# A change to a kernel

A Trainium2 kernel in Tile for eight cores. Each change is traced through the code before it is run; then its result is given, and at the end why.

## The inputs

From the reference program:

~~~python
kernel_name = 'mk_flamingo_gated_d2_seqx_r4_c39691'
~~~

The reference program's inputs, by name, type and shape, before any split over the cores:

~~~text
x: bfloat16 [2, 512, 1024]
ctx_4096: bfloat16 [2, 1024, 1024]
g_xattn: bfloat16 [2]
g_ffn: bfloat16 [2]
L0_xattn_x1_scale: bfloat16 [1]
L0_xattn_x1_zp: bfloat16 [1]
L0_xattn_x2_scale: bfloat16 [1]
L0_xattn_x2_zp: bfloat16 [1]
L0_ffn_W_org: bfloat16 [1024, 1024]
L0_ffn_lora_down: bfloat16 [8, 1024, 64]
L0_ffn_lora_up: bfloat16 [8, 64, 1024]
L0_ffn_lora_keys: bfloat16 [8, 128]
L0_ffn_Wq: bfloat16 [128, 1024]
L1_xattn_Wq: bfloat16 [1024, 1024]
L1_xattn_Wk: bfloat16 [1024, 256]
L1_xattn_Wv: bfloat16 [1024, 256]
L1_xattn_Wo: bfloat16 [1024, 1024]
L1_ffn_gate_w: bfloat16 [1025, 3]
L1_ffn_gate_b: bfloat16 [3]
L1_ffn_w1: bfloat16 [3, 1024, 1024]
L1_ffn_b1: bfloat16 [3, 1024]
L1_ffn_w2: bfloat16 [3, 1024, 1024]
L1_ffn_b2: bfloat16 [3, 1024]
~~~

## The kernel

This version passes the check below. Parts that the changes do not touch are left out, as marked.

~~~python
import contextlib
import math
import numpy as np
import concourse.bass as bass
import concourse.tile as tile
from concourse import mybir
from concourse.libnrt import PhysicalAddress, get_dma_mask_from_physical, logical_to_physical_core_id
from concourse.kernels.custom_comms import subchip_allgather
from concourse.kernels.custom_comms.operand import DstId, remote_transfer
F32 = mybir.dt.float32
BF = mybir.dt.bfloat16
U8 = mybir.dt.uint8
I32 = mybir.dt.int32
AF = mybir.ActivationFunctionType
ALU = mybir.AluOpType
AX = mybir.AxisListType
PSUM = bass.MemoryType.PSUM
GROUPS = [list(range(8))]
N_ARMS = subchip_allgather.NODE * (1 if subchip_allgather.plan(4, 0) == subchip_allgather.plan(4, 1) else 4)
D = 1024
KT = 8
HD = 32
VL = int(512 * 0.3)
SHIFT = 72.0
SUM_LO = 1e-33
SUM_HI = 1e35
CH = 256
IN_FLIGHT = 4
def to_rank0(lg, node):
    src, dst = (logical_to_physical_core_id(c, node, trn_type="TRN2") for c in (lg, lg - lg % 8))
    return dst, get_dma_mask_from_physical(src, dst)
def input_shard_spec():
    return {
        "x": ("core_a", ("core_b", "hbm"), None),
        "ctx_4096": ("core_a", None, None),
        "L0_ffn_W_org": (("core_a", "core_b", "hbm"), None),
    }
def kernel(tc, ins, outs):
    nc = tc.nc
    out = outs[0]
    S, V, A, P, T = nc.sync, nc.vector, nc.scalar, nc.gpsimd, nc.tensor
# ... lines 42 to 52 left out
    ENG = mybir.EngineType
    with contextlib.ExitStack() as es:
        cp = es.enter_context(tc.tile_pool(name="cp", bufs=1))
        xp = es.enter_context(tc.tile_pool(name="xp", bufs=2))
        sp = es.enter_context(tc.tile_pool(name="sp", bufs=2))
        ap_ = es.enter_context(tc.tile_pool(name="attn", bufs=2))
        p1 = es.enter_context(tc.tile_pool(name="p1", bufs=2, space=PSUM))
        phase = contextlib.ExitStack()
        gp = phase.enter_context(tc.tile_pool(name="pa", bufs=6, space=PSUM))
        def bank(name, shape=(128, 512), dtype=F32):
            return gp.tile(list(shape), dtype, name=name, tag="g")
# ... lines 64 to 67 left out
        slots = [cp.tile([128, KT * D], BF, name=f"slot{i}") if i not in (4, 5, 6) else None for i in range(8)]
        w2all = cp.tile([128, 3, KT * D], BF, name="w2all")
        for i in range(3):
            slots[4 + i] = w2all[:, i]
        def wide(i):
            return slots[i][:, :].rearrange("p (k n) -> p k n", k=KT)
        def ld(dst, src, gate=True):
            d = S.dma_start(out=dst, in_=src)
            if gate:
                if len(flight) >= IN_FLIGHT:
                    tc.add_manual_dep(
                        d.ins, flight[-IN_FLIGHT].ins.name,
                        mybir.DependencyInfo(mybir.DependencyClass.Sync, mybir.DependencyReason.DATA),
                        reason="bounded loads in flight")
                flight.append(d)
            return d
        def after(later, earlier, reason):
            tc.add_manual_dep(later.ins, earlier.ins.name,
                              mybir.DependencyInfo(mybir.DependencyClass.Sync, mybir.DependencyReason.DATA), reason=reason)
        def load_w(slot, ap, interleaved, step=2):
            t = wide(slot)
            if interleaved:
                v = ap.rearrange("(n p k) c -> p n k c", n=2, k=4)
                for n in range(2):
                    for k in range(0, 4, step):
                        ld(t[:, 4 * n + k:4 * n + k + step, :], v[:, n, k:k + step])
            else:
                v = ap.rearrange("(k p) c -> p k c", p=128)
                for k in range(0, KT, 2):
                    ld(t[:, k:k + 2, :], v[:, k:k + 2])
            return t
        early = slots[0]
# ... lines 100 to 112 left out
        sc_bf = cp.tile([128, 8], BF, name="sc_bf")
        x_bf = cp.tile([128, D], BF, name="x_bf")
        def ld_scale(eng, i, nm):
            eng.dma_start(out=sc_bf[:, 4 + i:5 + i], in_=ins[nm][None, :].to_broadcast([128, 1]))
        ld(x_bf[:], ins["x"][0])
        ld_scale(A, 2, "L0_xattn_x2_scale")
        ld_scale(A, 3, "L0_xattn_x2_zp")
        ld_scale(A, 0, "L0_xattn_x1_scale")
        ident = cp.tile([128, 128], BF, name="ident")
        P.dma_start(out=ident[:], in_=ident_d[:, :])
        ld_scale(P, 1, "L0_xattn_x1_zp")
        for i, nm in enumerate(("g_xattn", "g_ffn")):
            P.dma_start(out=sc_bf[:, 2 * i:2 * i + 2], in_=ins[nm][None, :].to_broadcast([128, 2]))
        tabs = cp.tile([128, 18], F32, name="tabs")
        same_b, first_b, vtm = tabs[:, 0:8], tabs[:, 8:16], tabs[:, 16:18]
        cv = ins["ctx_4096"][0].rearrange("(k p) n -> p k n", p=128)
        for k in range(KT):
            if k == KT - 1:
                ld(wo_raw[:], ins["L0_ffn_W_org"][:, :])
            ld(craw[:, k, :], cv[:, k])
        for a, nm in enumerate(("L1_xattn_Wk", "L1_xattn_Wv")):
            for k in range(0, KT, 4):
                ld(wkv[:, a, k:k + 4], ins[nm].rearrange("(k p) n -> p k n", p=128)[:, k:k + 4])
        identf = cp.tile([128, 128], F32, name="identf")
        lkeys = cp.tile([8, 128], BF, name="lkeys")
        ld(lkeys[:], ins["L0_ffn_lora_keys"][:, :], gate=False)
        ld(lwq[:], ins["L0_ffn_Wq"][:, :])
        ld(identf[:], ident_d[:, :])
        wTall = slots[4].rearrange("p (r f) -> p r f", r=8)
        lora = slots[5].rearrange("p (a k n) -> p a k n", a=2, k=KT)
        ldv = ins["L0_ffn_lora_down"].rearrange("e (n p k) r -> p n e (k r)", n=2, k=4)
        ldn = lora[:, 0].rearrange("p k n -> p (k n)").rearrange("p (n e k r) -> p n e k r", n=2, e=8, k=4)
        for n in range(2):
            for e in range(0, 8, 4):
                ld(ldn[:, n, e:e + 4].rearrange("p e k r -> p e (k r)"), ldv[:, n, e:e + 4])
        lupv = ins["L0_ffn_lora_up"].rearrange("e r n -> (e r) n").rearrange("(j p) n -> p j n", p=128)
        lup = lora[:, 1].rearrange("p k n -> p (k n)").rearrange("p (j n) -> p j n", j=4)
        for j in range(4):
            ld(lup[:, j], lupv[:, j])
        wq = load_w(6, ins["L1_xattn_Wq"], True, 1)
        gw_bf = cp.tile([128, KT, 3], BF, name="gw_bf")
        ld(gw_bf[:].rearrange("p (n k) c -> p n (k c)", n=2),
           ins["L1_ffn_gate_w"][0:D, :].rearrange("(n p k) c -> p n (k c)", n=2, k=4), gate=False)
        gwl = cp.tile([128, 6], BF, name="gwl")
        ld(gwl[:, 0:3], ins["L1_ffn_gate_w"][D:D + 1, :].to_broadcast([128, 3]), gate=False)
        ld(gwl[:, 3:6], ins["L1_ffn_gate_b"][None, :].to_broadcast([128, 3]), gate=False)
        b1r = cp.tile([24, 128], BF, name="b1r")
        ld(b1r[:], ins["L1_ffn_b1"].rearrange("e (k p) -> (e k) p", p=128), gate=False)
        K2 = [cp.tile([128, D], BF, name=f"K2_{u}") for u in range(4)]
        V2 = cp.tile([128, KT, 8, HD + 1], BF, name="V2")
        m4z = [cp.tile([128, 4, 128], BF, name=f"m4z{u}") for u in range(4)]
        Q2 = [cp.tile([128, 4, 128], BF, name=f"Q2_{u}") for u in range(4)]
        Qm = [cp.tile([128, 4, 128], BF, name=f"Qm_{u}") for u in range(4)]
        ones_bf = cp.tile([128, 128], BF, name="ones_bf")
        ones_f = cp.tile([128, 128], F32, name="ones_f")
        eps = cp.tile([128, 1], F32, name="eps")
        pay = cp.tile([8, 2, 8], F32, name="pay")
# ... lines 170 to 173 left out
        e_f = cp.tile([128, 4], F32, name="e_f")
# ... lines 175 to 182 left out
        kvs = cp.tile([128, 4, 1024], BF, name="kvs")
        plall = cp.tile([8, 8, 8], F32, name="plall")
        early_cc = contextlib.ExitStack()
        cc = early_cc.enter_context(tc.collective(
            replica_groups=GROUPS, shared_outs=[wTall, kvs[:, :, 0:256], kvs[:, :, 256:1024], plall[:]], sems=4, stream="early"))
        sem_w, sem_kv, sem_kv2, sem_s = cc.sems
        warm = bank("warm")
        def keep_warm(n):
            for _ in range(n):
                T.matmul(warm[:], lhsT=ones_bf[:], rhs=m4z[0][:].rearrange("p j q -> p (j q)"), start=True, stop=True)
        keep_warm(13)
        def halves(t):
            return [t[:, 0:512], t[:, 512:D]]
        def bn(src, st, i):
            V.bn_stats(st[:, i, :], src[i])
        def stats_end(st):
            mv = sp.tile([128, 2], F32, name="mv")
            V.bn_aggr(mv[:], st[:])
            rstd = sp.tile([128, 1], F32, name="rstd")
            A.activation(rstd[:], mv[:, 1:2], AF.Abs_reciprocal_sqrt, bias=eps[:])
            nm = sp.tile([128, 1], F32, name="nm")
            V.tensor_scalar(nm[:], mv[:, 0:1], -1.0, None, ALU.mult)
            return mv, rstd, nm
        def neg_mean(mv, rstd):
            nmr = sp.tile([128, 1], F32, name="nmr")
            V.tensor_scalar(nmr[:], mv[:, 0:1], rstd[:], -1.0, ALU.mult, ALU.mult)
            return nmr
        def normalise(src, mv, rstd, nm, h, nmr):
            (v, v0, v1), (a, a0, a1) = src
            A.activation(nmr, nm[:], AF.Copy, scale=rstd[:])
            V.tensor_scalar(h[:, v0:v1], v, mv[:, 0:1], rstd[:], ALU.subtract, ALU.mult)
            return A.activation(h[:, a0:a1], a, AF.Identity, scale=rstd[:], bias=nmr)
        def banks(ps):
            return (ps[0], 0, 512), (ps[1], 512, D)
        def keep(ps):
            xt = xp.tile([128, D], F32, name="xres")
            for n in range(2):
                A.copy(xt[:, n * 512:(n + 1) * 512], ps[n])
            return xt
        def stir(t, n):
            if t is None:
                t = p1.tile([128, 512], F32, name="stir", tag="b1")
            for _ in range(n):
                T.matmul(t[:, 320:448], lhsT=ones_bf[:], rhs=ident[:], start=True, stop=True)
        def s_logits():
            pl = p1.tile([1, 8], F32, name="pl", tag="b1")
            for k in range(KT):
                T.matmul(pl[:], lhsT=hs[:, k:k + 1], rhs=Gm[:, k, :], start=k == 0, stop=k == KT - 1)
            V.tensor_copy(pay[0:1, 0, :], pl[:])
        def transpose_h(h, scale=None, between=None):
            hT = xp.tile([128, KT, 128], BF, name="hT")
            for n in range(2):
                pt = bank("pt", (128, 4, 128), BF)
                for k in range(4):
                    T.transpose(pt[:, k, :], h[:, n * 512 + k:(n + 1) * 512:4], ident[:])
                dst = hT[:, 4 * n:4 * n + 4, :]
                if n == 1 and between is not None:
                    between()
                if n == 0:
                    V.tensor_copy(dst, pt[:]) if scale is None else V.tensor_scalar(dst, pt[:], scale, None, ALU.mult)
                else:
                    A.copy(dst, pt[:]) if scale is None else A.activation(dst, pt[:], AF.Copy, scale=scale)
            return hT
        st = sp.tile([128, 2, 6], F32, name="st")
        bn(halves(x_bf), st, 0)
        bn(halves(x_bf), st, 1)
        sc = cp.tile([128, 8], F32, name="sc")
        rs = cp.tile([128, 2], F32, name="rs")
        V.tensor_copy(sc[:, 6:8], sc_bf[:, 6:8])
        V.reciprocal(rs[:, 1:2], sc[:, 6:7])
        def quant(k, eng):
            if eng is A:
                A.activation(q2u[:, k, :], craw[:, k, :], AF.Identity, scale=rs[:, 1:2], bias=sc[:, 7:8])
            else:
                P.tensor_scalar(q2u[:, k, :], craw[:, k, :], rs[:, 1:2], sc[:, 7:8], ALU.mult, ALU.add)
        def center(k):
            V.tensor_scalar(q2[:, k, :], q2u[:, k, :], sc[:, 7:8], None, ALU.subtract)
# ... lines 260 to 265 left out
        qa = sp.tile([128, 2], F32, name="qa")
        V.tensor_scalar(qa[:, 0:1], rstd[:], rs[:, 0:1], None, ALU.mult)
        V.tensor_scalar(qa[:, 1:2], nmr[:], rs[:, 0:1], sc[:, 5:6], ALU.mult, ALU.add)
        V.tensor_scalar(q1u[:], x_bf[:], qa[:, 0:1], qa[:, 1:2], ALU.mult, ALU.add)
        V.tensor_scalar(q1b[:], q1u[:], sc[:, 5:6], None, ALU.subtract)
        q1T = xp.tile([128, KT, 128], BF, name="hT")
        keep_warm(4)
        pts = []
        for n in range(2):
            pts.append(bank("pt", (128, 4, 128), BF))
            for k in range(4):
                T.transpose(pts[n][:, k, :], q1b[:, n * 512 + k * 128:n * 512 + (k + 1) * 128], ident[:])
        keep_warm(2)
        quant(2, A)
# ... lines 280 to 288 left out
        tg = cp.tile([128, 4], F32, name="tg")
        g2 = cp.tile([128, 2, 4], F32, name="g2")
# ... lines 291 to 297 left out
        def g1(k):
            for n in range(2):
                T.matmul(ps_a[n], lhsT=q1T[:, k, :], rhs=q2[:, k, n * 512:(n + 1) * 512],
                         start=k == 0, stop=k == KT - 1)
        def own_keys(t):
            pt = p1.tile([128, KT, 128], BF, name="pt", tag="b1")
            for k in range(KT):
                T.transpose(pt[:, k, :], craw[:, bass.ds(kk + t, 1), k * 128:(k + 1) * 128].rearrange("p a n -> p (a n)"), ident[:])
            A.copy(cT[:, :, t * 128:(t + 1) * 128], pt[:])
# ... lines 307 to 309 left out
        pt = p1.tile([128, KT, 128], BF, name="pt", tag="b1")
# ... lines 311 to 327 left out
        c1 = cp.tile([128, 1], F32, name="c1")
        V.tensor_scalar(c1[:], tg[:, 0:1], sc[:, 4:5], sc[:, 6:7], ALU.mult, ALU.mult)
        x1 = xp.tile([128, D], F32, name="xres")
        st = sp.tile([128, 2, 6], F32, name="st")
# ... lines 332 to 336 left out
        x1h = cp.tile([128, 2, D], BF, name="x1h")
# ... lines 338 to 340 left out
        pk = p1.tile([128, 8], BF, name="pk", tag="b1")
        T.transpose(pk[:], lkeys[:], ident[0:8, 0:8])
        kT = cp.tile([128, 8], BF, name="kT")
        A.copy(kT[:], pk[:])
        ps_kv = [bank("ps_kv") for _ in range(2)]
        def own_k(g):
            for k in range(KT):
                T.matmul(ps_kv[0][:, g * 256:(g + 1) * 256], lhsT=wkv[:, 0, k, g * 128:(g + 1) * 128],
                         rhs=cT[:, k, :], start=k == 0, stop=k == KT - 1)
        def own_v(t):
            for k in range(KT):
                T.matmul(ps_kv[1][:, t * 256:(t + 1) * 256], lhsT=cT[:, k, t * 128:(t + 1) * 128],
                         rhs=wkv[:, 1, k, :], start=k == 0, stop=k == KT - 1)
        own_k(0)
        pg = p1.tile([128, KT, 8], F32, name="pg", tag="b1")
# ... lines 356 to 362 left out
        nmr = sp.tile([128, 1], F32, name="nmr")
        h1 = xp.tile([128, D], BF, name="h")
        normalise(((x1[:, 0:768], 0, 768), (x1[:, 768:D], 768, D)), mv, rstd, nm, h1, nmr[:])
        Gm = cp.tile([128, KT, 8], F32, name="Gm")
        A.activation(Gm[:], pg[:], AF.Copy, scale=1.0 / (512.0 * math.sqrt(128.0)))
        phs = p1.tile([128, KT], F32, name="phs", tag="b1")
# ... lines 369 to 372 left out
        hs = sp.tile([128, KT], F32, name="hs")
# ... lines 374 to 379 left out
        P.dma_start(out=tabs[:], in_=tab_d[bass.ds(pidg * 128, 128), :])
# ... lines 381 to 387 left out
        wqp = wide(7)
        def permute_q(k, eng):
            for g in range(2):
                eng.tensor_copy(
                    wqp[:, k, g * 512:(g + 1) * 512].rearrange("p (j l d) -> p j l d", j=4, l=4),
                    wq[:, k, g * 512:(g + 1) * 512].rearrange("p (l j d) -> p j l d", j=4, l=4),
                )
# ... lines 395 to 401 left out
        for j in (0, 2, 1, 3):
            if j == 0:
                pc = p1.tile([128, 64], F32, name="pc", tag="b1")
# ... lines 405 to 410 left out
        lg = sp.tile([128, 8, 8], F32, name="lg")
        V.tensor_tensor(lg[:], pc[:].rearrange("p (r e) -> p e r", e=8), same_b[:, None, :].to_broadcast([128, 8, 8]), ALU.mult)
        ls = sp.tile([128, 8], F32, name="ls")
        V.reduce_sum(ls[:], lg[:], axis=AX.X)
        nmx = sp.tile([128, 1], F32, name="nmx")
        V.tensor_reduce(nmx[:], ls[:], AX.X, ALU.max, negate=True)
        ce = sp.tile([128, 8], F32, name="ce")
        cs = sp.tile([128, 1], F32, name="cs")
        A.activation(ce[:], ls[:], AF.Exp, bias=nmx[:], accum_out=cs[:])
        cr = sp.tile([128, 1], F32, name="cr")
        V.reciprocal(cr[:], cs[:])
        cf = sp.tile([128, 4], F32, name="cf")
# ... lines 423 to 425 left out
        hlT = cp.tile([128, 4, 128], BF, name="hlT")
# ... lines 427 to 431 left out
        for n in range(2):
            for j in range(4):
                T.matmul(ps_b[n], lhsT=hlT[:, j, :], rhs=lup[:, j, n * 512:(n + 1) * 512],
                         start=False, stop=j == 3)
        def put_k(u, cpy):
            g, a = u // 2, u % 2
            for i in range(2):
                cpy(K2[u][64 * i:64 * i + HD, :].rearrange("p (r c) -> p r c", r=4),
                    kvs[64 * i + 32 * a:64 * i + 32 * a + HD, :, g * 256:(g + 1) * 256])
        def put_v(r4, cpy):
            cpy(V2[:, 2 * r4:2 * r4 + 2].rearrange("p t v c -> p (t v) c")[:, :, 0:HD],
                kvs[:, r4, 512:1024].rearrange("p (x d) -> p x d", d=HD))
        for k in range(4):
            permute_q(k, P)
        st = sp.tile([128, 2, 6], F32, name="st")
# ... lines 447 to 451 left out
        nmr = sp.tile([128, 1], F32, name="nmr")
        h2 = xp.tile([128, D], BF, name="h")
# ... lines 454 to 456 left out
        def exchange(sem, c0, c1):
            for arm in tc.SwitchCoreId([mybir.EngineType.Pool], n=N_ARMS):
                me = subchip_allgather.plan(4, arm.node_id_4 & 1)[arm.pa.phys]
                cc.remote_dma_fused([
                    remote_transfer(
                        dst_ids=[DstId(rid=PhysicalAddress.from_phys(w.dst).rid, pnc=PhysicalAddress.from_phys(w.dst).pnc)],
                        dma_engine_mask=w.engines, remote_sem=sem.sem, src=kvo[:, c0:c1], dst=kvs[:, me.rank, c0:c1])
                    for w in me.writes])
        A.copy(kvo[:, 0:256], ps_kv[0][:, 0:256])
# ... lines 466 to 470 left out
        exchange(sem_kv2, 256, 1024)
        cc.wait_inc(sem_kv, 16, acquire=[kvs[:, :, 0:256]])
        cc.wait_inc(sem_kv2, 16, acquire=[kvs[:, :, 256:1024]])
        early_cc.close()
        permute_q(6, V)
# ... lines 476 to 482 left out
        loaded = len(flight)
        wo = load_w(0, ins["L1_xattn_Wo"], False)
        after(flight[loaded], last, "Wo behind K")
        w1 = [load_w(1 + e, ins["L1_ffn_w1"][e], True) for e in range(3)]
        w2 = [load_w(4 + e, ins["L1_ffn_w2"][e], False) for e in range(2)]
        x2 = keep(ps_b)
        x2h = x1h
        def PT(i):
            return wide(7)[:, i % 4].rearrange("p (i c) -> p i c", i=2)
        P.tensor_copy(x2h[:, 0], x2[:])
        P.tensor_tensor(x2h[:, 1], x2[:], x2h[:, 0], ALU.subtract)
        def q_part(pq, g, k0, k1):
            for k in range(k0, k1):
                for j in range(4):
                    T.matmul(pq[:, j, :], lhsT=wqp[:, k, g * 512 + j * 128:g * 512 + (j + 1) * 128], rhs=h2T[:, k, :],
                             start=k + j == 0, stop=k + j == KT + 2)
        def q_out(pq, g, xs=(0, 1)):
            for x in xs:
                for i in range(2):
                    dst, src = Q2[2 * g + x][64 * i:64 * i + 32], pq[64 * i + 32 * x:64 * i + 32 * x + 32]
                    A.activation(dst, src, AF.Copy, scale=HD ** -0.5)
        pq = [p1.tile([128, 4, 128], F32, name="pq", tag="b1") for _ in range(2)]
        q_part(pq[0], 0, 0, KT)
# ... lines 506 to 509 left out
        p2 = phase.enter_context(tc.tile_pool(name="p2", bufs=2, space=PSUM, reuse_waits="tile"))
        pm = phase.enter_context(tc.tile_pool(name="pm", bufs=2, space=PSUM, reuse_waits="tile"))
        nms = [cp.tile([128, 4, 2], F32, name=f"nm{u}") for u in range(4)]
        sums = cp.tile([128, 4, 8], F32, name="sums")
        def row_max(u, h, wide_ps=False):
            if wide_ps:
                pw = p2.tile([128, 2, 2, 256], F32, name="psmw", tag="b2")
                ps = [pw[:, i] for i in range(2)]
            else:
                ps = [pm.tile([128, 2, 256], F32, name="psm", tag="m1")[:] for _ in range(2)]
            for x in range(2):
                for i in range(2):
                    T.matmul(ps[i][:, x, :], lhsT=Q2[u][64 * i:64 * i + 64, 2 * h + x, :],
                             rhs=K2[u][64 * i:64 * i + 64].rearrange("p (r c) -> p r c", r=4)[:, :, 0:64],
                             start=True, stop=True)
            for i in range(2):
                V.tensor_reduce(nms[u][:, 2 * h:2 * h + 2, i:i + 1], ps[i], AX.X, ALU.max, negate=True)
        def put_max_rows(u, shift):
            V.tensor_scalar(m4z[u][:, :, 32:128:64], nms[u][:], shift, None, ALU.add)
        def put_max(u):
            pt = p1.tile([128, 4, 128], F32, name="ptm", tag="b1")
            for j in range(4):
                T.matmul(pt[:, j, :], lhsT=m4z[u][:, j, :], rhs=ident[:], start=True, stop=True)
            V.tensor_tensor(Qm[u][:], pt[:], Q2[u][:], ALU.add)
        korder = (0, 1, 2, 3, 4, 6, 5, 7)
        def x2_part(ps_o, n):
            for t in range(2):
                T.matmul(ps_o[n], lhsT=ident[:], rhs=x2h[:, t, n * 512:(n + 1) * 512], start=t == 0, stop=False)
        def wo_part(ps_o, OT, ks, ns=(0, 1)):
            for n in ns:
                for k in ks:
                    T.matmul(ps_o[n], lhsT=OT[:, k, :], rhs=wo[:, k, n * 512:(n + 1) * 512],
                             start=False, stop=k == 7)
        def put_o(OT, u, Ou):
            pto = p1.tile([128, 2, 128], BF, name="pto", tag="b1")
            for i in range(2):
                T.transpose(pto[:, i, :], Ou[:, 4 * i:4 * i + 4, :].rearrange("p j d -> p (j d)"), ident[:])
            k0 = 4 * (u // 2) + u % 2
            V.tensor_copy(OT[:, k0:k0 + 3:2, :], pto[:])
        def last_o(ps_o, OT, Ou, po, warm):
            pto = [p1.tile([128, 128], BF, name="pto1", tag="b1"), p2.tile([128, 128], BF, name="pto2", tag="b2")]
            for i in range(2):
                T.transpose(pto[i][:], Ou[:, 4 * i:4 * i + 4, :].rearrange("p j d -> p (j d)"), ident[:])
            for i in range(2):
                V.tensor_copy(OT[:, 5 + 2 * i, :], pto[i][:])
            V.tensor_copy(sums[:, 3, :], po[:, :, HD])
            warm()
            wo_part(ps_o, OT, (5,))
            wo_part(ps_o, OT, (7,))
        def divide(u, po):
            rc = sp.tile([128, 8], F32, name="rc")
            V.reciprocal(rc[:], po[:, :, HD])
            Ou = ap_.tile([128, 8, HD], BF, name="Ou", bufs=2)
            for x in ((slice(0, 4), slice(4, 8)) if u == 3 else (slice(0, 8),)):
                V.scalar_tensor_tensor(out=Ou[:, x], in0=po[:, x, 0:HD], scalar=tg[:, 1:2],
                                       in1=rc[:, x, None].to_broadcast([128, x.stop - x.start, HD]), op0=ALU.mult, op1=ALU.mult)
            if u < 3:
                V.tensor_copy(sums[:, u, :], po[:, :, HD])
            return Ou
        b1f = cp.tile([128, 24], F32, name="b1f")
        okr = sp.tile([128, 2], F32, name="okr")
        okf = sp.tile([128, 2], BF, name="okf")
        def flags():
            V.tensor_reduce(okr[:, 0:1], sums[:].rearrange("p u x -> p (u x)"), AX.X, ALU.min)
            V.tensor_reduce(okr[:, 1:2], sums[:].rearrange("p u x -> p (u x)"), AX.X, ALU.max)
            V.tensor_scalar(okf[:, 0:1], okr[:, 0:1], SUM_LO, None, ALU.is_ge)
            V.tensor_scalar(okf[:, 1:2], okr[:, 1:2], SUM_HI, None, ALU.is_le)
        def flags_out():
            pok = p1.tile([1, 2], F32, name="pok", tag="b1")
            T.matmul(pok[:], lhsT=ones_bf[:, 0:1], rhs=okf[:], start=True, stop=True)
            V.reduce_sum(pay[0:1, 1, 5:6], pok[:], axis=AX.X)
        def attention():
            OT = xp.tile([128, KT, 128], BF, name="hT")
            hot = p2.tile([128, 2, 512], F32, name="psJ", tag="b2")
            def heat(t, n):
                for _ in range(n):
                    T.matmul(t[:, 0, :], lhsT=ones_bf[:], rhs=Q2[0][:].rearrange("p j q -> p (j q)"), start=True, stop=True)
            row_max(0, 0)
            hot = p2.tile([128, 2, 512], F32, name="hot", tag="b2")
            row_max(0, 1, True)
            q_part(pq[1], 1, 3, KT)
            idle = sp.tile([128, 1], F32, name="idle")
# ... lines 592 to 596 left out
            heat(hot, 3)
            w2.append(load_w(6, ins["L1_ffn_w2"][2], False))
            warm3 = None
            pts, po, Ous, spare = {}, {}, {}, {}
            ps_o = None
            def scores(u, kt):
                ps = p2.tile([128, 2, 512], F32, name="psS", tag="b2")
                for i in range(2):
                    T.matmul(ps[:, i, :], lhsT=K2[u][64 * i:64 * i + 64, kt * 128:(kt + 1) * 128],
                             rhs=Qm[u][64 * i:64 * i + 64].rearrange("p j q -> p (j q)"), start=True, stop=True)
                pts[u, kt] = PT(8 * u + kt)
                A.activation(pts[u, kt], ps[:], AF.Exp)
            def pv(u, kt):
                if kt == 0:
                    pot = p1.tile([128, 512], F32, name="po", tag="b1")
# ... lines 612 to 618 left out
                if u == 0 and kt < KT - 1:
                    T.matmul(spare[u], lhsT=ones_bf[:], rhs=Q2[0][:].rearrange("p j q -> p (j q)")[:, 0:248], start=False, stop=False)
                if kt == KT - 1:
                    Ous[u] = divide(u, po[u])
            seq = [(u, kt) for u in range(4) for kt in range(KT)]
            when = (1, 3, 10, 12, 14, 16)
            for ix, (u, kt) in enumerate(seq):
# ... lines 626 to 637 left out
                if ix == 24:
                    pb = p1.tile([128, 24], BF, name="pb", tag="b1")
                    T.transpose(pb[:], b1r[:], ident[0:24, 0:24])
                    V.tensor_copy(b1f[:], pb[:])
                if ix == 18:
                    ps_o = [pm.tile([128, 512], F32, name="ps_o", tag="m1")[:] for _ in range(2)]
# ... lines 644 to 653 left out
            warm3 = p2.tile([128, 2, 512], F32, name="warm3", tag="b2")
# ... lines 655 to 658 left out
        def attention_true_max(ps_o):
            OT = xp.tile([128, KT, 128], BF, name="hT")
            for u in range(4):
                for j in range(4):
                    for i in range(2):
                        ps = p2.tile([128, D], F32, name="psM", tag="b2")
                        for n in range(2):
                            T.matmul(ps[:, n * 512:(n + 1) * 512], lhsT=Q2[u][64 * i:64 * i + 64, j, :],
                                     rhs=K2[u][64 * i:64 * i + 64, n * 512:(n + 1) * 512], start=True, stop=True)
                        V.tensor_reduce(nms[u][:, j, i:i + 1], ps[:], AX.X, ALU.max, negate=True)
                put_max_rows(u, 0.0)
                put_max(u)
                pot = [p1.tile([128, 512], F32, name="poT", tag="b1") for _ in range(2)]
                for kt in range(KT):
                    ps = p2.tile([128, 2, 512], F32, name="psS", tag="b2")
                    for i in range(2):
                        T.matmul(ps[:, i, :], lhsT=K2[u][64 * i:64 * i + 64, kt * 128:(kt + 1) * 128],
                                 rhs=Qm[u][64 * i:64 * i + 64].rearrange("p j q -> p (j q)"), start=True, stop=True)
                    pt = PT(kt)
                    A.activation(pt, ps[:], AF.Exp)
                    for i in range(2):
                        T.matmul(pot[i][0:HD + 1, :], lhsT=V2[:, kt, 4 * (u // 2) + u % 2 + 2 * i, :], rhs=pt[:, i, :],
                                 start=kt == 0, stop=kt == KT - 1)
                oT = wide(7)[:, 6:8, :].rearrange("p a c -> p (a c)").bitcast(F32).rearrange("p (i c) -> p i c", i=2)
                for i in range(2):
                    V.tensor_copy(oT[0:HD + 1, i, :], pot[i][0:HD + 1, :])
                pob = p1.tile([128, 512], F32, name="po", tag="b1")
                pob = pob[:, 0:8 * (HD + 1)].rearrange("p (x d) -> p x d", d=HD + 1)
                for i in range(2):
                    for j in range(4):
                        T.transpose(pob[:, 4 * i + j, :], oT[0:HD + 1, i, j * 128:(j + 1) * 128], identf[0:HD + 1, 0:HD + 1])
                put_o(OT, u, divide(u, pob))
            for n in range(2):
                x2_part(ps_o, n)
            wo_part(ps_o, OT, korder)
        ps_o = attention()
        h3 = xp.tile([128, D], BF, name="h")
        h3T = xp.tile([128, KT, 128], BF, name="hT")
        x3 = xp.tile([128, D], F32, name="xres")
        s3 = cp.tile([128, 2], F32, name="s3")
        gwlf = cp.tile([128, 6], F32, name="gwlf")
        V.tensor_copy(gwlf[:], gwl[:])
        acts = cp.tile([128, 3, KT, 128], BF, name="acts")
        w2v = w2all[:].rearrange("p e (k n) -> p e k n", k=KT)
        ofin = cp.tile([128, D], BF, name="ofin")
        ov = out.rearrange("b (r p) n -> p (b r) n", p=128)
        b2 = x1h[:, 0, :]
        P.memset(b2, 0.0)
        ld(b2[0:3], ins["L1_ffn_b2"][:, :], gate=False)
        gall = cp.tile([8, 8, 8], F32, name="gall")
        oall = wide(7)
        cuts = (0, 256, 512, 768, D)
        oparts = [oall[:, :, a:b] for a, b in zip(cuts, cuts[1:])]
        fns = (AF.Tanh, AF.Gelu, AF.Silu)
        def norm3(ps_o):
            st = sp.tile([128, 2, 6], F32, name="st")
            for i in range(2):
                bn(ps_o, st, i)
            mv, rstd, nm = stats_end(st)
            normalise(banks(ps_o), mv, rstd, nm, h3, s3[:, 1:2])
            V.tensor_copy(s3[:, 0:1], rstd[:])
        def transpose3():
            for n in range(2):
                pt = p1.tile([128, 4, 128], BF, name="pt", tag="b1")
                for k in range(4):
                    T.transpose(pt[:, k, :], h3[:, n * 512 + k:(n + 1) * 512:4], ident[:])
                (A.copy, V.tensor_copy)[n](h3T[:, 4 * n:4 * n + 4, :], pt[:])
        def late(stream):
            return tc.collective(replica_groups=GROUPS, shared_outs=[gall[:]] + oparts, sems=1 + len(oparts), stream=stream)
        rsum = sp.tile([128, 1], F32, name="rsum")
        ok_f = sp.tile([1, 1], F32, name="ok_f")
        oki = sp.tile([1, 1], I32, name="oki")
        def to_experts(ps_o):
            norm3(ps_o)
            transpose3()
            A.activation(junk[:], h3[:], AF.Abs, accum_out=rsum[:])
            for n in range(2):
                A.copy(x3[:, n * 512:(n + 1) * 512], ps_o[n])
        def experts(cc, again):
            def up(e, fh, between=None):
                pp = bank("pp", (128, 4, 128))
                for f4 in range(4):
                    f = 4 * fh + f4
                    if f4 == 2 and between is not None:
                        between()
                    for k in range(KT):
                        T.matmul(pp[:, f4, :], lhsT=w1[e][:, k, f * 128:(f + 1) * 128], rhs=h3T[:, k, :],
                                 start=k == 0, stop=k == KT - 1)
                return e, fh, pp
            def act(e, fh, pp):
                for f4 in range(4):
                    f = 4 * fh + f4
                    A.activation(acts[:, e, f, :], pp[:, f4, :], fns[e], bias=b1f[:, 8 * e + f:8 * e + f + 1])
            glg = sp.tile([128, 3], F32, name="glg")
            def strengths():
                pgl = p1.tile([128, 4], F32, name="pgl", tag="b1")
                for k in range(KT):
                    T.matmul(pgl[:, 0:3], lhsT=h3T[:, k, :], rhs=gw_bf[:, k, :], start=k == 0, stop=k == KT - 1)
                V.tensor_tensor(glg[:], pgl[:, 0:3], gwlf[:, 3:6], ALU.add)
                V.tensor_copy(pay[0:1, 1, 2:5], glg[0:1, :])
                flags()
                pst = p1.tile([1, 2], F32, name="pst", tag="b1")
                T.matmul(pst[:], lhsT=rsum[:], rhs=vtm, start=True, stop=True)
                V.tensor_copy(pay[0:1, 1, 0:2], pst[:])
            up00 = up(0, 0, strengths)
# ... lines 764 to 767 left out
            pgb = p1.tile([128, 512], F32, name="pgb", tag="b1")
            act(*up(0, 1))
            T.matmul(pgb[:, 0:64], lhsT=ones_f[0:1, :], rhs=gall[0:1].rearrange("p r f -> p (r f)"), start=True, stop=True)
            up10 = up(1, 0)
            def pick(r, e, k0, k1, first):
                to = Qm[2 * r + k0 // 4][:, k0 % 4:k0 % 4 + k1 - k0, :]
                if first:
                    V.tensor_scalar(to, acts[:, e, k0:k1, :], sel[:, r, e:e + 1], None, ALU.mult)
                else:
                    V.scalar_tensor_tensor(to, acts[:, e, k0:k1, :], sel[:, r, e:e + 1], to, ALU.mult, ALU.add)
            gv = pgb[:, 0:64].rearrange("p (r f) -> p f r", f=8)
            gb = sp.tile([128, 5, 8], F32, name="gb")
            V.tensor_tensor(gb[:, 0:2], gv[:, 0:2], same_b[:, None, :].to_broadcast([128, 2, 8]), ALU.mult)
            V.tensor_tensor(gb[:, 2:5], gv[:, 2:5], first_b[:, None, :].to_broadcast([128, 3, 8]), ALU.mult)
            vts = sp.tile([128, 5], F32, name="vts")
            V.reduce_sum(vts[:], gb[:], axis=AX.X)
            rat = sp.tile([128, 1], F32, name="rat")
            V.tensor_scalar(rat[:], vts[:, 0:1], 1e-8, None, ALU.add)
            V.reciprocal(rat[:], rat[:])
            V.tensor_tensor(rat[:], rat[:], vts[:, 1:2], ALU.mult)
            LG = sp.tile([128, 2, 3], F32, name="LG")
            V.scalar_tensor_tensor(LG[:, 0, :], gwlf[:, 0:3], rat[:], glg[:], ALU.mult, ALU.add)
            V.scalar_tensor_tensor(LG[:, 1, :], gwlf[:, 0:3], rat[:], vts[:, 2:5], ALU.mult, ALU.add)
            gt = sp.tile([128, 3], F32, name="gt")
            V.tensor_tensor(gt[:, 0:1], LG[:, 1, 0:1], LG[:, 1, 1:2], ALU.is_ge)
            V.tensor_tensor(gt[:, 1:2], LG[:, 1, 0:1], LG[:, 1, 2:3], ALU.is_ge)
            V.tensor_tensor(gt[:, 2:3], LG[:, 1, 1:2], LG[:, 1, 2:3], ALU.is_ge)
            rk = sp.tile([128, 3], F32, name="rk")
            V.scalar_tensor_tensor(rk[:, 0:1], gt[:, 0:1], -1.0, gt[:, 1:2], ALU.mult, ALU.subtract)
            V.tensor_scalar(rk[:, 0:1], rk[:, 0:1], 2.0, None, ALU.add)
            V.scalar_tensor_tensor(rk[:, 1:2], gt[:, 0:1], 1.0, gt[:, 2:3], ALU.add, ALU.subtract)
            V.tensor_tensor(rk[:, 2:3], gt[:, 1:2], gt[:, 2:3], ALU.add)
            sel = sp.tile([128, 2, 3], F32, name="sel")
            V.memset(sel[:], 0.0)
            for r in range(2):
                V.tensor_scalar(sel[:, r, 1:2], rk[:, 2 * r:2 * r + 1], 2.0, None, ALU.is_equal)
                V.tensor_scalar(sel[:, r, 2 * r:2 * r + 1], rk[:, 2 * r:2 * r + 1], 2.0, None, ALU.not_equal)
            top = sp.tile([1, 2], I32, name="top")
            for r in range(2):
                V.scalar_tensor_tensor(top[:, r:r + 1], sel[0:1, r, 2:3], 2.0, sel[0:1, r, 1:2], ALU.mult, ALU.add)
            first = sp.tile([128, 3], F32, name="first")
            V.tensor_scalar(first[:, 0:2], rk[:, 0:2], 0.0, None, ALU.is_equal)
            V.scalar_tensor_tensor(first[:, 0:1], sel[:, 0, 1:2], first[:, 1:2], first[:, 0:1], ALU.mult, ALU.add)
            V.tensor_scalar(first[:, 1:2], first[:, 0:1], -1.0, 1.0, ALU.mult, ALU.add)
            nmx2 = sp.tile([128, 1], F32, name="nmx2")
            V.tensor_reduce(nmx2[:], LG[:, 0, :], AX.X, ALU.max, negate=True)
            gs = sp.tile([128, 3], F32, name="gs")
            gsum = sp.tile([128, 1], F32, name="gsum")
            V.tensor_scalar(gs[:], LG[:, 0, :], nmx2[:], None, ALU.add)
            P.tensor_tensor(gs[:], e_f[:, 0:3], gs[:], ALU.pow)
            for k in (0, 4):
                pick(0, 0, k, k + 4, True)
            V.reduce_sum(gsum[:], gs[:], axis=AX.X)
            gr = sp.tile([128, 1], F32, name="gr")
            V.reciprocal(gr[:], gsum[:])
            V.tensor_scalar(gs[:], gs[:], gr[:], None, ALU.mult)
            v1 = sp.tile([128, 1], F32, name="v1")
            V.tensor_reduce(v1[:], gs[:], AX.X, ALU.max)
            t1 = sp.tile([128, 4], F32, name="t1")
            V.tensor_tensor(t1[:, 0:1], gs[:, 0:1], gs[:, 1:2], ALU.min)
            V.tensor_tensor(t1[:, 1:2], gs[:, 0:1], gs[:, 1:2], ALU.max)
            V.tensor_tensor(t1[:, 2:3], t1[:, 1:2], gs[:, 2:3], ALU.min)
            V.tensor_tensor(t1[:, 3:4], t1[:, 0:1], t1[:, 2:3], ALU.max)
            den = sp.tile([128, 1], F32, name="den")
            V.scalar_tensor_tensor(den[:], v1[:], 1e-8, t1[:, 3:4], ALU.add, ALU.add)
            V.reciprocal(den[:], den[:])
            V.tensor_tensor(den[:], den[:], tg[:, 3:4], ALU.mult)
            wv = sp.tile([128, 2], F32, name="wv")
            V.tensor_tensor(wv[:, 0:1], v1[:], den[:], ALU.mult)
            V.tensor_tensor(wv[:, 1:2], t1[:, 3:4], den[:], ALU.mult)
            wt = sp.tile([128, 2], F32, name="wt")
            for r in range(2):
                V.tensor_scalar(wt[:, r:r + 1], wv[:, 0:1], first[:, r:r + 1], None, ALU.mult)
                V.scalar_tensor_tensor(wt[:, r:r + 1], wv[:, 1:2], first[:, 1 - r:2 - r], wt[:, r:r + 1], ALU.mult, ALU.add)
            V.reduce_sum(ok_f[:], gv[0:1, 5, :], axis=AX.X)
            V.tensor_copy(oki[:], ok_f[:])
            act(*up10)
            pwt = p1.tile([128, 32], F32, name="pwt", tag="b1")
            T.matmul(pwt[:, 0:24], lhsT=ident[:], rhs=w2v[:, :, :, 0:1].rearrange("p e k o -> p (e k o)"), start=True, stop=True)
            T.matmul(pwt[:, 24:25], lhsT=ident[:], rhs=b2[:, 0:1], start=True, stop=True)
            act(*up(1, 1))
            selp = p1.tile([3, 2, 128], F32, name="selp", tag="b1")
            for r in range(2):
                T.transpose(selp[:, r, :], sel[:, r, :], identf[:])
            selT = sp.tile([128, 2, 128], BF, name="selT")
            P.memset(selT[:], 0.0)
            V.tensor_copy(selT[0:3], selp[:])
            for r, first_one in ((0, False), (1, True)):
                for k in (0, 4):
                    pick(r, 1, k, k + 4, first_one)
            act(*up(2, 0))
            pick(1, 2, 0, 4, False)
            act(*up(2, 1))
            for k in range(4, 8):
                pick(1, 2, k, k + 1, False)
            chosen = [nc.values_load(top[:, r:r + 1], engines=(ENG.PE,), min_val=0, max_val=2) for r in range(2)]
            pf, part = {}, {}
            for c, r in ((0, 0), (1, 0), (0, 1), (1, 1), (2, 0), (2, 1), (3, 0), (3, 1)):
                s = slice(cuts[c], cuts[c + 1])
                if r == 0:
                    pf[c] = bank("pf0", (128, cuts[c + 1] - cuts[c]))
                    pr = pf[c]
                else:
                    pr = bank("pf1", (128, cuts[c + 1] - cuts[c]))
                T.matmul(pr[:], lhsT=selT[:, r, :], rhs=b2[:, s], start=True, stop=False)
                for k in range(KT):
                    T.matmul(pr[:], lhsT=Qm[2 * r + k // 4][:, k % 4, :],
                             rhs=w2v[:, bass.ds(chosen[r], 1), k, s].rearrange("p e n -> p (e n)"),
                             start=False, stop=k == KT - 1)
                if r == 0:
                    part[c] = sp.tile([128, 512], F32, name="part")[:, 0:cuts[c + 1] - cuts[c]]
                    V.scalar_tensor_tensor(part[c], pr[:], wt[:, 0:1], x3[:, s], ALU.mult, ALU.add)
                    continue
                V.scalar_tensor_tensor(ofin[:, s], pr[:], wt[:, 1:2], part[c], ALU.mult, ALU.add)
                if again:
                    inc = cc.remote_dma_broadcast_einops(oparts[c], ofin[:, s], remote_sem=cc.sems[1 + c], repeat="R p f -> S p R f")
                    cc.wait_inc(cc.sems[1 + c], inc, acquire=[oparts[c]])
                    S.dma_start(out=ov[:, :, s], in_=oparts[c])
                    continue
                sem = cc.sems[1 + c]
                for arm in tc.SwitchCoreId([ENG.Pool], n=N_ARMS):
                    rank = arm.logical % 8
                    dst, mask = to_rank0(arm.logical, arm.node_id_4)
                    to = PhysicalAddress.from_phys(dst)
                    cc.remote_dma_fused([
                        remote_transfer(dst_ids=[DstId(rid=to.rid, pnc=to.pnc)], dma_engine_mask=mask, remote_sem=sem.sem,
                                        src=ofin[:, s], dst=oall[:, rank, s])])
                    if rank == 0:
                        total = sum(bin(to_rank0(arm.logical + r, arm.node_id_4)[1]).count("1") for r in range(8))
                        cc.wait_inc(sem, total, acquire=[oall[:, :, s]])
                S.dma_start(out=ov[:, :, s], in_=oall[:, :, s])
        to_experts(ps_o)
        phase.close()
        phase = contextlib.ExitStack()
        gp = phase.enter_context(tc.tile_pool(name="pc", bufs=6, space=PSUM, reuse_waits="tile"))
        with late("late") as cc:
            experts(cc, False)
        phase.close()
        n_ok = nc.values_load(oki[:], min_val=0, max_val=8 * 256)
        with tc.If(n_ok < 8 * 256):
            with contextlib.ExitStack() as phase:
                p2 = phase.enter_context(tc.tile_pool(name="p2r", bufs=2, space=PSUM))
                pm = phase.enter_context(tc.tile_pool(name="pmr", bufs=2, space=PSUM))
                ps_o = [pm.tile([128, 512], F32, name="ps_o", tag="m1")[:] for _ in range(2)]
                attention_true_max(ps_o)
                to_experts(ps_o)
            with contextlib.ExitStack() as phase:
                gp = phase.enter_context(tc.tile_pool(name="pcr", bufs=6, space=PSUM))
                with late("again") as cc:
                    experts(cc, True)
~~~

## The check

Each version is built for the chip and then run in the instruction-level simulator with its race detector on. The run must end, and the outputs must be finite and agree with the reference within bounds. A version can fail by a data race, a semaphore race, a deadlock, NaN or inf, wrong values, a read of memory that it has not written, or a refusal by the build. The simulator fills memory that was never written with NaN and refuses most reads of bytes that still belong to an earlier tile. Tile gives a tile its slot at its first write; tiles of one tag take their slots in the order in which the code first writes them, while other ready work may be reordered; a deadlock over slots is found when the kernel is built.

## Change 1, to the kernel above

~~~diff
--- before.py
+++ after.py
@@ -702,9 +702,8 @@
         w2v = w2all[:].rearrange("p e (k n) -> p e k n", k=KT)
         ofin = cp.tile([128, D], BF, name="ofin")
         ov = out.rearrange("b (r p) n -> p (b r) n", p=128)
-        b2 = x1h[:, 0, :]
-        P.memset(b2, 0.0)
-        ld(b2[0:3], ins["L1_ffn_b2"][:, :], gate=False)
+        b2 = kvs[:, 0:3].rearrange("p e n -> p (e n)")
+        ld(b2, ins["L1_ffn_b2"].rearrange("e n -> (e n)")[None, :].to_broadcast([128, 3 * D]), gate=False)
         gall = cp.tile([8, 8, 8], F32, name="gall")
         oall = wide(7)
         cuts = (0, 256, 512, 768, D)
@@ -839,19 +838,21 @@
             for r in range(2):
                 V.tensor_scalar(wt[:, r:r + 1], wv[:, 0:1], first[:, r:r + 1], None, ALU.mult)
                 V.scalar_tensor_tensor(wt[:, r:r + 1], wv[:, 1:2], first[:, 1 - r:2 - r], wt[:, r:r + 1], ALU.mult, ALU.add)
+            we = sp.tile([128, 3], F32, name="we")
+            V.tensor_scalar(we[:], sel[:, 0, :], wt[:, 0:1], None, ALU.mult)
+            V.scalar_tensor_tensor(we[:], sel[:, 1, :], wt[:, 1:2], we[:], ALU.mult, ALU.add)
+            def add_b2(eng, c):
+                xs = x3[:, cuts[c]:cuts[c + 1]]
+                for e in range(3):
+                    eng.scalar_tensor_tensor(xs, b2[:, e * D + cuts[c]:e * D + cuts[c + 1]], we[:, e:e + 1], xs, ALU.mult, ALU.add)
+            for c in (2, 3):
+                add_b2(P, c)
             V.reduce_sum(ok_f[:], gv[0:1, 5, :], axis=AX.X)
             V.tensor_copy(oki[:], ok_f[:])
             act(*up10)
             pwt = p1.tile([128, 32], F32, name="pwt", tag="b1")
             T.matmul(pwt[:, 0:24], lhsT=ident[:], rhs=w2v[:, :, :, 0:1].rearrange("p e k o -> p (e k o)"), start=True, stop=True)
-            T.matmul(pwt[:, 24:25], lhsT=ident[:], rhs=b2[:, 0:1], start=True, stop=True)
             act(*up(1, 1))
-            selp = p1.tile([3, 2, 128], F32, name="selp", tag="b1")
-            for r in range(2):
-                T.transpose(selp[:, r, :], sel[:, r, :], identf[:])
-            selT = sp.tile([128, 2, 128], BF, name="selT")
-            P.memset(selT[:], 0.0)
-            V.tensor_copy(selT[0:3], selp[:])
             for r, first_one in ((0, False), (1, True)):
                 for k in (0, 4):
                     pick(r, 1, k, k + 4, first_one)
@@ -861,6 +862,8 @@
             for k in range(4, 8):
                 pick(1, 2, k, k + 1, False)
             chosen = [nc.values_load(top[:, r:r + 1], engines=(ENG.PE,), min_val=0, max_val=2) for r in range(2)]
+            for c in (0, 1):
+                add_b2(V, c)
             pf, part = {}, {}
             for c, r in ((0, 0), (1, 0), (0, 1), (1, 1), (2, 0), (2, 1), (3, 0), (3, 1)):
                 s = slice(cuts[c], cuts[c + 1])
@@ -869,11 +872,10 @@
                     pr = pf[c]
                 else:
                     pr = bank("pf1", (128, cuts[c + 1] - cuts[c]))
-                T.matmul(pr[:], lhsT=selT[:, r, :], rhs=b2[:, s], start=True, stop=False)
                 for k in range(KT):
                     T.matmul(pr[:], lhsT=Qm[2 * r + k // 4][:, k % 4, :],
                              rhs=w2v[:, bass.ds(chosen[r], 1), k, s].rearrange("p e n -> p (e n)"),
-                             start=False, stop=k == KT - 1)
+                             start=k == 0, stop=k == KT - 1)
                 if r == 0:
                     part[c] = sp.tile([128, 512], F32, name="part")[:, 0:cuts[c + 1] - cuts[c]]
                     V.scalar_tensor_tensor(part[c], pr[:], wt[:, 0:1], x3[:, s], ALU.mult, ALU.add)
~~~

### Trace

1. The diff in order.
   - Hunk 1: `b2` moves from `x1h[:, 0, :]` (memset, then three rows loaded) to `kvs[:, 0:3]` flattened. One ungated DMA on `S` fills it with the 3 × 1024 biases, repeated on 128 partitions.
   - Hunk 2a: a new `we` tile `[128, 3]` in `sp`, and `add_b2`, which adds weighted biases into `x3` in place. `P` does chunks 2 and 3.
   - Hunk 2b: the `pwt[:, 24:25]` matmul, `selp` (tag "b1"), `selT`, its Pool memset and its copy are removed.
   - Hunk 3: `V` does chunks 0 and 1 after `chosen` is loaded.
   - Hunk 4: the bias matmul is removed. The first expert matmul has `start=k == 0`.

2. Shape of the new `b2`. `kvs = cp.tile([128, 4, 1024], BF, name="kvs")`, so `kvs[:, 0:3]` is 3 × 1024 contiguous bf16 elements, which flatten to `[128, 3072]`, or 6144 bytes of the 8192 per partition. The source is `e n -> (e n)`, 3072 elements, then `[None, :]` and a broadcast to `[128, 3 * D]` = `[128, 3072]`. The sizes agree. The old load wrote `L1_ffn_b2` into a BF tile without a cast, so the dtype matches, which HWDGE needs since the Trainium skill's DMA page ties casts to SWDGE. Only the source repeats; each destination byte is named once.

3. Does the load overwrite keys or values that are still needed? `kvs` is written by peers through `remote_transfer(... dst=kvs[:, me.rank, c0:c1])`. Two waits acquire it, `cc.wait_inc(sem_kv, 16, acquire=[kvs[:, :, 0:256]])` and the one for 256 to 1024. The readers are `put_k` and `put_v`, which copy into `K2` and `V2`. For `u = 0`, `i = 0`, `put_k` reads partitions 0 to 31, columns 0 to 255. For `u = 3`, `i = 1` it reads partitions 96 to 127, columns 256 to 511. `put_v` reads columns 512 to 1023 for each rank. The calls are partly left out, but the scores and the PV matmuls consume `K2` and `V2`, so the copies come before the end of `attention()`. The new load is written after `ps_o = attention()`. It accesses the same tile `kvs`, so Tile orders it behind those reads and the acquires.

4. Can a peer's write arrive after the load? The four slots of `kvs` are each acquired before use. `early_cc.close()` follows. The later collectives, "late" and "again", share `gall[:]` and `oparts`, which lie in another tile and in `wide(7)`, not in `kvs`. No later remote write names `kvs`. A late arrival would have broken the K and V copies themselves; the acquires cover all 1024 columns.

5. The fallback branch. `attention_true_max` reads `K2`, `V2`, `Q2` and `x2h`, not `kvs`. `b2` therefore survives for `experts(cc, True)`. `x2h` is `x1h`, which the old `b2` overwrote; now it stays intact. `to_experts(ps_o)` writes `x3` afresh with `A.copy` before the second `add_b2`, so the bias is not added twice.

6. Who writes `we` and its inputs? `sel` is zeroed and then filled for r = 0, 1, and `wt[:, 0:1]` and `wt[:, 1:2]` are both written in the loop directly above. The first write of `we` is `sel[:, 0, :]` times `wt[:, 0:1]`; the second adds `sel[:, 1, :]` times `wt[:, 1:2]`, in place at identical addresses. All three columns are covered. `V` to `V` hazards get Tile semaphores.

7. Arithmetic. The old form had `pr = b2[e_r] + sum`, then `pr * wt[r]`, summed over r onto `x3`. The new form adds `sum_e b2[e] * we[e]`, with `we[e]` the sum over r of `sel[r, e] * wt[r]`. For picks 0 and 2, `we = (wt0, 0, wt1)`, and `x3 + wt0*b2[0] + wt1*b2[2]` is the same quantity. Slices: chunk 0, e = 0 reads `b2[:, 0:256]`; chunk 1, e = 1 reads 1280 to 1535; chunk 3, e = 2 reads 2816 to 3071, ending exactly at 3072. The values are finite on all partitions, since all 128 are loaded.

8. Order on `x3`. `A.copy` writes `x3` in `to_experts`. Pool updates columns 512 to 1023 and Vector 0 to 511, three in-place steps per chunk. `part[c]` reads `x3[:, s]` later in program order, so each chunk's read follows its updates. Chunks split exactly at 512. Pool's dependent instructions read the same 16 partitions per core that the previous one wrote, so the core-to-core hazard of the Trainium skill's GPSIMD page does not arise.

9. Is the Pool operation legal? `P.scalar_tensor_tensor` has bf16 `in0` in SBUF, an fp32 `[P, 1]` scalar in SBUF, and fp32 `in1` and output in SBUF. No PSUM operand is present. The kernel uses `P.tensor_scalar` and `P.tensor_tensor` with similar operands, but prints no `P.scalar_tensor_tensor`; the Trainium skill does not say whether Pool takes this form. A refusal remains possible, with nothing printed that supports one. On Vector, both SBUF inputs start at partition 0, so the different-quadrant hang does not apply.

10. Does removing the bias matmul leave stale PSUM? Each `pf0` or `pf1` is now opened by k = 0 with `start=True` and closed at k = 7 over the same 128 partitions and columns. The `start=True` matmul overwrites every element, and one tile of a six-buffer pool owns its bank, so no other group is open there.

11. What goes with the removed block? `selp` was one allocation of tag "b1"; without it the next "b1" users simply take the slots in order, and `selT` had no other reader. The `pwt[:, 24:25]` matmul made PE touch `b2`; PE no longer reads `b2`, so that wait has no purpose. `pwt[:, 0:24]` still touches the `w2` loads. `identf` keeps its use in the fallback.

12. Could the queues cycle? Pool's `add_b2` needs `we`, made by Vector, which needs `gs` from Pool's earlier `pow`. It also needs the `b2` load on `S`, which waits only on earlier work, the `kvs` copies among it. Pool's output transfers come afterwards and need `ofin`. The direction is one way.

13. Space: `we` holds 12 bytes of data per buffer, and `selT` returns 512 per buffer. `kvs` already existed.

14. Weighing. No race, stale read or value difference was found. The riskiest access is the DMA over `kvs`, closed by the acquires and by the tracked `put_k` and `put_v` reads of the same tile. The remaining doubt is the unprecedented Pool instruction. The forecast is a pass, with a build refusal as the main alternative.

Verdict before the run: it passes the check (chance of passing: 77 in 100).

### Result

The version was refused by the build.

~~~text
ValueError: I-2617: Engine Pool is invalid for TensorScalarPtr instruction. Must be DVE. A scalar_tensor_tensor runs only on the Vector engine (DVE), and the compiler refuses the program. Use nc.vector.scalar_tensor_tensor
~~~

## Trying a fix

Step 9 left this open as an unprecedented instruction; the build settles it. Message I-2617 says Engine Pool is invalid for TensorScalarPtr, and that a scalar_tensor_tensor runs only on the Vector engine. The change brings it about in `for c in (2, 3):` with `add_b2(P, c)`: `eng` is then `P`, which is `nc.gpsimd`, and `eng.scalar_tensor_tensor` is issued there three times per chunk. The call `add_b2(V, c)` for chunks 0 and 1 is legal, and no other printed `scalar_tensor_tensor` runs on Pool. A repair can give chunks 2 and 3 an engine that takes the fused multiply-add. Passing `V` does so with no scratch tile; splitting it on Pool into `tensor_scalar` and `tensor_tensor` would need a place for the product.

~~~diff
--- before.py
+++ after.py
@@ -847,5 +847,5 @@
                     eng.scalar_tensor_tensor(xs, b2[:, e * D + cuts[c]:e * D + cuts[c + 1]], we[:, e:e + 1], xs, ALU.mult, ALU.add)
             for c in (2, 3):
-                add_b2(P, c)
+                add_b2(V, c)
             V.reduce_sum(ok_f[:], gv[0:1, 5, :], axis=AX.X)
             V.tensor_copy(oki[:], ok_f[:])
~~~

All four calls of `add_b2` now issue the fused form on Vector, so the refusal goes. Columns, weights and order on `x3` stay the same, and no tile or semaphore count is added. Vector meets the `b2` load earlier in its queue, but that load needs only earlier work, so no cycle forms. The remaining risk is a fault the refusal hid, above all the reuse of the remotely written `kvs`, whose left-out readers cannot be checked. Chance of passing: 86 in 100.

The patched version passed the check.

The run confirms that chunks 2 and 3 build and pass on `V`, and that the refusal hid no second fault the check can see; the patched version was not run on a chip. The patch cures the fault. It gives up Pool's share of the bias adds. Another place to mend is `add_b2`, as a separate multiply and add on Pool; no run tested that.

## Why change 1 failed

The deciding rule is the one the message states: the engine is part of an instruction's legality, and operands that all lie in SBUF with agreeing shapes do not open this form to Pool. Before the change the biases entered through the matmul with `lhsT=selT[:, r, :]` and `rhs=b2[:, s]` on the Tensor engine, and every printed `scalar_tensor_tensor` was called on `V`.

On a chip. The build refuses this version, so no program exists and nothing reaches a chip.

The trace in hindsight. Step 9 went wrong. It put the right question, noted that the kernel "prints no `P.scalar_tensor_tensor`", and then left it as "a refusal remains possible, with nothing printed that supports one"; step 14 still forecast a pass. The printed code gave a hint, not a proof: every `scalar_tensor_tensor` in the printed parts of the passing kernel is called on `V`, while the compute forms printed for Pool are `tensor_copy`, `tensor_scalar`, `tensor_tensor` and `memset`. The restriction itself is an instruction rule that shows in the message.

The trace named no second fault, and the patched version keeps the `b2` load over `kvs` that it ranked riskiest and passes the check.

To carry over. When a change moves work to Pool, directly or through a helper's `eng` argument, check each instruction form against the engine: a `scalar_tensor_tensor` is accepted only on Vector, even with every operand in SBUF.
